# A change to a kernel

A Trainium2 kernel in raw Bass. Each change is traced through the code before it is run; then its result is given, and at the end why.

## The inputs

From the reference program:

~~~python
kernel_name = 'mk_audio_tower_d1_tok_aud1d1024_r4_7cfa3a'
~~~

The reference program's inputs, by name, type and shape:

~~~text
x: float32 [64, 2048]
L0_tok_W_h: float32 [32, 1024]
L0_tok_b_h: float32 [1024]
L0_tok_W_o: float32 [1024, 256]
L0_tok_b_o: float32 [256]
L0_tok_W_r: float32 [32, 256]
L0_tok_b_r: float32 [256]
L0_ffn_wqkv: float32 [2, 256, 1536]
L0_ffn_q_scale: float32 [2, 64]
L0_ffn_k_scale: float32 [2, 64]
L0_ffn_wo: float32 [2, 512, 256]
L0_ffn_ln_g: float32 [2, 256]
L0_ffn_ln_b: float32 [2, 256]
L0_ffn_w1: float32 [2, 256, 1364]
L0_ffn_b1: float32 [2, 1364]
L0_ffn_w2: float32 [2, 682, 256]
L0_ffn_b2: float32 [2, 256]
~~~

## The kernel

This version passes the check below. Parts that the changes do not touch are left out, as marked.

~~~python
from contextlib import ExitStack
import numpy as np
import concourse.bass as bass
from concourse import mybir
F32 = mybir.dt.float32
F32R = mybir.dt.float32r
BF16 = mybir.dt.bfloat16
ALU = mybir.AluOpType
ACT = mybir.ActivationFunctionType
AX_X = mybir.AxisListType.X
P = 128
ROWS, LENGTH = 64, 2048
PATCH = 16
TOKENS = LENGTH // PATCH
D = 256
KD = D // P
MID = 1024
KM = MID // P
IH, IHD = 16, 16
HEADS, HD = 8, 64
INNER = HEADS * HD
KI = INNER // P
HID = int(D * 4 * 2 / 3)
# ... lines 24 to 27 left out
DEPTH = 2
GROUP = 4
GROUPS = ROWS // GROUP
GT = GROUP * TOKENS
STACK = 3 * PATCH + 2 * (PATCH + 2)
EPS = 1e-5
MASKED = -1e30
def need(eng, sem, n):
    if not isinstance(n, int) or n > 0:
        eng.wait_ge(sem, n)
def take_wait(dve, scratch):
    dve.memset(scratch, 0.0)
class Memory:
    def __init__(self, nc, ctx, stage):
        self.nc, self.ctx, self.stage, self.sems = nc, ctx, stage, []
    def sb(self, name, shape, dt=F32):
        return self.ctx.enter_context(self.nc.sbuf_tensor(f"{self.stage}_{name}", shape, dt))
    def psum(self, name, shape, dt=F32):
        return self.ctx.enter_context(self.nc.psum_tensor(f"{self.stage}_{name}", shape, dt))
    def sem(self, name):
        s = self.nc.alloc_semaphore(f"{self.stage}_{name}")
        self.sems.append(s)
        return s
# ... lines 51 to 53 left out
def constants(nc, m):
    return {
        "ident": m.sb("ident", [P, P]),
# ... lines 57 to 59 left out
        "neg_half": m.sb("neg_half", [P, IH]),
    }
def split(dve, hi, lo, src, count, n):
    dve.tensor_copy(hi, src).then_inc(count, 1)
    dve.wait_ge(count, n + 1)
    dve.tensor_tensor(lo, src, hi.bitcast(F32), ALU.subtract).then_inc(count, 1)
def min_int(n, bound):
    return min(n, bound) if isinstance(n, int) else n
def run_eights(eng, count, depth, body, loop=True):
    head = -(-(depth + 2) // 8) * 8 if loop else count
    for t in range(head):
        body(t, t // 8, t % 8, lambda lag: 0 <= t - lag < count)
    if loop:
        with eng.Fori(head // 8, count // 8) as i:
            for u in range(8):
                body(8 * i + u, i, u, lambda lag: True)
    for t in range(count, count + depth):
        body(t, t // 8, t % 8, lambda lag: 0 <= t - lag < count)
def turn_slot(i, u, lag, size):
    return 8 // size * i + (u - lag) // size, (u - lag) % size
def front(nc, c, weights, tables, x, W_h, b_h, W_o, b_o, W_r, b_r, h_out, n_out):
# ... lines 81 to 87 stand in the diff
        x_stack = m.sb("x_stack", [P, 2, GROUP, STACK], F32R)
        w_stack = m.sb("w_stack", [STACK, NW], F32R)
        wo_hi = m.sb("wo_tok_hi", [P, KM, D], F32R)
        wo_lo = m.sb("wo_tok_lo", [P, KM, D], F32R)
        xT = m.sb("xT", [STACK, 2, GT], F32R)
# ... lines 93 to 99 stand in the diff
        mv = n.sb("mv", [P, 4, 2])
        eps = n.sb("eps", [P, 1])
        zero = n.sb("zero", [P, 1])
        var = n.sb("var", [P, 1])
        rstd = n.sb("rstd", [P, 4])
        v1 = n.sb("v1", [P, 4, IH, W])
# ... lines 106 to 110 left out
        E = n.sb("E", [P, 2, 4, 512])
        outT = n.sb("outT", [P, 4, P])
        rsum = n.sb("rsum", [P, IH])
        att = n.sb("att", [P, 2, IH, IHD])
        h2 = n.sb("h2", [P, 4, D])
# ... lines 116 to 121 left out
        n2 = n.sb("n2", [P, 4, D])
        with ExitStack() as only_start:
# ... lines 124 to 127 left out
            wo = ms.sb("wo_tok", [P, KM, D])
            wo_half = ms.sb("wo_half", [P, KM, D])
# ... lines 130 to 135 left out
        ps_out = ps_five.rearrange("p (h d) -> p h d", d=W)
        ps_hid = banks[:, 6]
        ps_h = banks[:, 7, 0:D]
        x_in = [m.sem("x_in0"), m.sem("x_in1")]
        w_clear, win_in, wo_in, win_split, wo_halved, wo_split, stacked, ones_set = [m.sem(k) for k in (
            "w_clear", "win_in", "wo_in", "win_split", "wo_halved", "wo_split", "stacked", "ones_set")]
        x_hi, x_lo, xT_ps, xT_ready, xT_used = [m.sem(k) for k in ("x_hi", "x_lo", "xT_ps", "xT_ready", "xT_used")]
        hid_ps, tanh_done, hid_done, hi_done, lo_done, h_ps, h_done = [m.sem(k) for k in (
            "hid_ps", "tanh_done", "hid_done", "hi_done", "lo_done", "h_ps", "h_done")]
        cleared, made, pads, sel_made = [m.sem(k) for k in ("cleared", "made", "pads", "sel_made")]
        stored = [n.sem(f"st{k}") for k in range(4)]
        s = {k: n.sem(k) for k in (
            "stat", "aggr", "eps", "rstd", "norm", "cT_ps", "cT_ready", "S_ps", "max_done", "mT_ps", "mT_ready",
            "shifted", "exp_done", "outT_ps", "outT_ready", "out_ps", "recip", "att_done", "h2_done", "stat2",
# ... lines 150 to 153 left out
        with nc.Block() as block:
            @block.sync
            def _(sp):
# ... lines 157 to 169 left out
                def body(t, i, u, on):
                    if on(0) and u % 4 == 0 and not (isinstance(t, int) and t < 8):
# ... lines 172 to 174 left out
                    if isinstance(t, int) and t == 8:
                        tables.load(sp)
                    if on(STORE):
                        _, slot = turn_slot(i, u, STORE, 4)
                        b = t - STORE
# ... lines 180 to 183 left out
                run_eights(sp, ROWS, STORE, body)
# ... lines 185 to 187 left out
            def _(pool):
                pool.memset(c["ident"][:], 0.0).then_inc(cleared, 1)
                pool.memset(x_stack[:].bitcast(F32), 1.0).then_inc(ones_set, 1)
                pool.wait_ge(cleared, 1)
                pool.affine_select(out=c["ident"][:], in_=c["ident"][:], compare_op=ALU.not_equal, fill=1.0, base=0,
# ... lines 193 to 196 left out
                pool.memset(zero[:], 0.0).then_inc(pads, 1)
                for ap, value in ((centre[:], -1.0 / TOKENS), (sel[:], 0.0), (c["ident_b"][:], 0.0),
                                  (c["causal"][:], 0.0), (c["neg_half"][:], -0.5)):
# ... lines 200 to 216 left out
                pool.wait_ge(stacked, 64)
                pool.wait_ge(wo_split, 2)
                pool.wait_ge(pads, 5)
                def cast(t, i, u, half):
                    b = 2 * (t - 4) + half
# ... lines 222 to 228 stand in the diff
                                       ALU.subtract).then_inc(lo_done, 1)
                def body(t, i, u, on):
                    if on(5):
                        cast(t - 1, i + (u - 1) // 8, (u - 1) % 8, 1)
                    if on(DONE):
                        b, (turn, slot) = t - DONE, turn_slot(i, u, DONE, 4)
                        need(pool, s["att_done"], b + 1)
                        need(pool, stored[slot], 32 * turn)
                        pool.tensor_tensor(h2[:, slot], att[:, slot % 2].rearrange("p h d -> p (h d)"),
                                           h[:, (u - DONE) % 8], ALU.add).then_inc(s["h2_done"], 1)
                    if on(STAT):
                        b, (_, slot) = t - STAT, turn_slot(i, u, STAT, 4)
                        need(pool, s["aggr"], b + 1)
                        need(pool, s["rstd"], b)
                        pool.tensor_tensor(var[:], mv[:, slot, 1:2], eps[:], ALU.add).then_inc(s["eps"], 1)
                        need(pool, s["eps"], b + 1)
                        need(pool, s["norm"], b - 3)
                        pool.tensor_tensor(rstd[:, slot:slot + 1], var[:], c["neg_half"][:, 0:1], ALU.pow
# ... lines 247 to 249 left out
                    if on(DONE):
                        b, (turn, slot) = t - DONE, turn_slot(i, u, DONE, 4)
                        need(pool, s["aggr2"], b + 1)
                        need(pool, s["rstd2"], b)
                        pool.tensor_tensor(var2[:], mv2[:, slot, 1:2], eps[:], ALU.add).then_inc(s["eps2"], 1)
                        need(pool, s["eps2"], b + 1)
                        need(pool, s["n2_done"], b - 3)
                        pool.tensor_tensor(rstd2[:, slot:slot + 1], var2[:], c["neg_half"][:, 0:1], ALU.pow
                                           ).then_inc(s["rstd2"], 1)
                        need(pool, s["rstd2"], b + 1)
                        need(pool, s["n2_ready"], b)
                        pool.tensor_tensor(prod2[:], mv2[:, slot, 0:1], rstd2[:, slot:slot + 1], ALU.mult
                                           ).then_inc(s["prod2"], 1)
# ... lines 263 to 273 stand in the diff
                act.activation(wo_half[:], wo[:], ACT.Copy, scale=0.5).then_inc(wo_halved, 1)
                def tanh(t, half):
                    b = 2 * (t - 4) + half
                    need(act, hid_ps, b + 1)
                    need(act, hid_done, b - 1)
                    act.activation(th[:, half], ps_hid, ACT.Tanh, scale=0.5).then_inc(tanh_done, 1)
                def body(t, i, u, on):
                    if on(STAT):
                        b = t - STAT
                        need(act, h_ps, b + 1)
                        need(act, s["h2_done"], b - 7)
                        act.activation(h[:, (u - STAT) % 8], ps_h, ACT.Copy).then_inc(h_done, 1)
                    if on(STORE):
                        b, (turn, slot) = t - STORE, turn_slot(i, u, STORE, 4)
# ... lines 288 to 291 left out
                    if on(CENT):
                        b = t - CENT
                        need(act, s["cT_ps"], b + 1)
                        need(act, s["S_ps"], b - 1)
                        act.activation(cT[:, (u - CENT) % 2], ps_turn, ACT.Copy).then_inc(s["cT_ready"], 1)
# ... lines 297 to 301 left out
                    if on(SCORE):
                        b = t - SCORE
# ... lines 304 to 308 left out
                    if on(SCORE):
                        for g in range(2):
                            need(act, s["shifted"], b + 1)
                            need(act, s["outT_ps"], b - 1)
                            act.activation(E[:, (u - SCORE) % 2, 2 * g:2 * g + 2], ps_S[:, 2 * g:2 * g + 2], ACT.Exp
# ... lines 314 to 316 left out
                    if on(WEIGH):
                        b = t - WEIGH
                        need(act, s["outT_ps"], b + 1)
                        need(act, s["out_ps"], b)
                        act.activation(outT[:], ps_turn, ACT.Copy).then_inc(s["outT_ready"], 1)
                run_eights(act, ROWS, STORE, body)
            @block.vector
            def _(dve):
# ... lines 325 to 328 left out
                def silu(t, half):
# ... lines 330 to 332 left out
                    dve.scalar_tensor_tensor(hid[:, half], th[:, half], 1.0, ps_hid, ALU.add, ALU.mult
                                             ).then_inc(hid_done, 1)
                def body(t, i, u, on):
                    if isinstance(t, int) and t == 2:
                        dve.wait_ge(wo_halved, 1)
                        split(dve, wo_hi[:], wo_lo[:], wo_half[:], wo_split, 0)
                        dve.wait_ge(pads, 5)
                    if isinstance(t, int) and t == 9:
# ... lines 341 to 343 left out
                    if on(SCORE):
                        b = t - SCORE
# ... lines 346 to 349 left out
                                              ps_S[:, 2 * g:2 * g + 2].rearrange("p k (j t) -> p k j t", j=4), AX_X,
                                              ALU.max).then_inc(s["max_done"], 1)
                    if on(DONE):
                        b = t - DONE
                        need(dve, s["out_ps"], b + 1)
                        need(dve, s["att_done"], b)
# ... lines 356 to 362 stand in the diff
                        b, (_, slot) = t - STAT, turn_slot(i, u, STAT, 4)
                        need(dve, h_done, b + 1)
                        need(dve, s["aggr"], b)
                        dve.bn_stats(stats[:], h[:, (u - STAT) % 8]).then_inc(s["stat"], 1)
                        need(dve, s["stat"], b + 1)
                        need(dve, s["norm"], b - 3)
                        take_wait(dve, scratch[:])
                        dve.bn_aggr(mv[:, slot], stats[:]).then_inc(s["aggr"], 1)
                    if on(0) and u % 4 == 1:
# ... lines 372 to 377 left out
                        dve.tensor_tensor(x_stack[:, slot, :, 2 * PATCH:3 * PATCH], x_tok[:, slot],
                                          x_stack[:, slot, :, 0:PATCH].bitcast(F32), ALU.subtract).then_inc(x_lo, 1)
                    if on(4):
                        silu(t, 0)
                    if on(STAT):
                        b, (_, slot) = t - STAT, turn_slot(i, u, STAT, 4)
                        need(dve, s["rstd"], b + 1)
                        need(dve, s["outT_ps"], b - 3)
                        dve.tensor_scalar(v1[:, slot, :, 0:IHD],
                                          h[:, (u - STAT) % 8].rearrange("p (h d) -> p h d", d=IHD), mv[:, slot, 0:1],
                                          rstd[:, slot:slot + 1], ALU.subtract, ALU.mult).then_inc(s["norm"], 1)
                    if on(DONE):
                        b, (_, slot) = t - DONE, turn_slot(i, u, DONE, 4)
# ... lines 391 to 397 left out
                run_eights(dve, ROWS, STORE, body)
            @block.tensor
            def _(pe):
                pe.wait_ge(made, 1)
                def hidden(t, i, u, half):
# ... lines 403 to 407 left out
                    if isinstance(t, int) and b == 0:
# ... lines 409 to 412 left out
                def row_out(t, i, u, lo, hi):
                    b, slot, r = t - OUT, u // 4, u % 4
                    tok = slice(r * P, (r + 1) * P)
                    if lo == 0:
                        if isinstance(t, int) and b == 0:
                            pe.wait_ge(wo_split, 2)
                        need(pe, h_done, b)
                        first = pe.matmul(ps_h, xT[:, slot, tok], w_stack[:, MID:NW], start=True, stop=False)
                        if r == GROUP - 1:
                            first.then_inc(xT_used, 1)
                    for k in range(lo, hi):
                        if r == 0:
                            need(pe, lo_done, 16 * i + u // 4 * 8 - 16 + k + 1)
                        pe.matmul(ps_h, hid_hi[:, slot, k, tok], wo_hi[:, k], start=False, stop=False)
                        pe.matmul(ps_h, hid_hi[:, slot, k, tok], wo_lo[:, k], start=False, stop=False)
                        last = pe.matmul(ps_h, hid_lo[:, slot, k, tok], wo_hi[:, k], start=False, stop=(k == KM - 1))
                    if hi == KM:
                        last.then_inc(h_ps, 1)
                def body(t, i, u, on):
                    if on(SCORE):
                        b, slot = t - SCORE, (u - SCORE) % 2
                        need(pe, s["cT_ready"], b + 1)
                        need(pe, s["exp_done"], 2 * b)
                        for j in range(4):
                            for k in range(4):
                                own = slice(W * k, W * k + W)
# ... lines 439 to 444 stand in the diff
                            pe.wait_ge(pads, 5)
                            pe.wait_ge(sel_made, 4)
                        need(pe, s["norm"], b + 1)
                        need(pe, s["outT_ready"], b - 2)
                        for j in range(4):
                            last = pe.matmul(ps_turn[:, j], v1[:, slot, 4 * j:4 * j + 4].rearrange("p h d -> p (h d)"),
                                             centre[:], start=True, stop=True)
                        last.then_inc(s["cT_ps"], 1)
                    if on(0) and u % 4 == 3:
# ... lines 454 to 457 left out
                        for r in range(GROUP):
                            last = pe.transpose(ps_hid[0:STACK, r * P:(r + 1) * P], x_stack[:, u // 4, r].bitcast(F32),
                                                c["ident"][:])
                        last.then_inc(xT_ps, 1)
                    if on(OUT):
# ... lines 463 to 465 left out
                    if on(SCORE):
                        b = t - SCORE
                        need(pe, s["max_done"], 2 * b + 2)
                        need(pe, s["cT_ready"], min_int(t - CENT + 1, ROWS))
                        need(pe, s["outT_ready"], b - 1)
                        if isinstance(t, int) and b == 0:
# ... lines 472 to 474 left out
                    if on(OUT):
                        row_out(t, i, u, 4, 6)
                    if on(SCORE):
                        b = t - SCORE
                        need(pe, s["mT_ready"], b + 1)
                        for j in range(4):
                            for k in range(4):
                                own = slice(W * k, W * k + W)
                                last = pe.matmul(ps_S[:, k, j * P:(j + 1) * P], sel[own, j], topT[own], start=False,
                                                 stop=(j == 3), skip_group_check=True)
                        last.then_inc(s["shifted"], 1)
                    if on(OUT):
# ... lines 487 to 489 left out
                    if on(WEIGH):
                        b, (_, slot) = t - WEIGH, turn_slot(i, u, WEIGH, 4)
                        need(pe, s["exp_done"], 2 * b + 2)
                        need(pe, s["mT_ready"], min_int(t - SCORE + 1, ROWS))
                        need(pe, s["cT_ready"], min_int(t - CENT + 1, ROWS))
                        need(pe, s["outT_ready"], b)
                        for j in range(4):
                            for k in range(4):
                                last = pe.matmul(ps_turn[W * k:W * k + W, j], v1[:, slot, 4 * j + k],
# ... lines 499 to 512 stand in the diff
FULL = KH - 1
WHOLE = FULL * P
TAIL = 2 * FULL
NB = TAIL + 1
G_AT = 64
def run_from(eng, base, count, depth, body):
    head = -(-(depth + 2) // 4) * 4
    def peeled(t):
        body(base + t, (base + t) // 4, t % 4, lambda lag: 0 <= t - lag < count)
    for t in range(head):
        peeled(t)
    with eng.Fori(head // 4, count // 4) as i:
        for u in range(4):
            body(4 * i + (base + u), i + base // 4, u, lambda lag: True)
    for t in range(count, count + depth):
        peeled(t)
class Tables:
    def __init__(self, nc, m, q_scale, k_scale, cos, sin, ln_g, ln_b, b1):
# ... lines 531 to 534 left out
        self.g_col = m.sb("g_col", [P, DEPTH, KD])
        self.b_col = m.sb("b_col", [P, DEPTH, KD])
# ... lines 537 to 540 left out
        self.cleared, self.loaded, self.made = m.sem("tab_clear"), m.sem("tab_ld"), m.sem("tabs")
        self.columns = m.sem("col_ld")
    def clear(self, pool):
        pool.memset(self.b1_col[:], 0.0).then_inc(self.cleared, 1)
    def load(self, sp):
        slow = {"allow_slow_non_contiguous": True}
        for layer in range(DEPTH):
            for k, src in enumerate((self.q_scale, self.k_scale)):
                sp.dma_start(self.scales[:, layer, k], src[layer].partition_broadcast(P)).then_inc(self.loaded, 16)
        sp.dma_start(self.cos_t[:], self.cos).then_inc(self.loaded, 16)
        sp.dma_start(self.sin_t[:], self.sin).then_inc(self.loaded, 16)
        sp.wait_ge(self.cleared, 1)
        for layer in range(DEPTH):
# ... lines 554 to 564 left out
    def scale(self, dve):
        half = HD // 2
        dve.wait_ge(self.loaded, 16 * (2 * DEPTH + 2))
        for layer in range(DEPTH):
            scales = self.scales[:, layer]
            dve.tensor_tensor(self.cos_s[:, layer, :, 0], self.cos_t[:], scales, ALU.mult).then_inc(self.made, 1)
            for lo, hi in ((0, half), (half, 0)):
                dve.tensor_tensor(self.sin_s[:, layer, :, 0, lo:lo + half], self.sin_t[:, :, lo:lo + half],
                                  scales[:, :, hi:hi + half], ALU.mult).then_inc(self.made, 1)
class Weights:
    PIECES = KD + 1
    def __init__(self, nc, m, wqkv, wo, w1, w2, b2):
        self.wqkv, self.wo, self.w1, self.w2, self.b2 = wqkv, wo, w1, w2, b2
        self.stage = m.sb("stage", [P, KH * D])
        self.w_hi = m.sb("w_hi", [P, KD, 3 * INNER], F32R)
        self.w_lo = m.sb("w_lo", [P, KD, 3 * INNER], F32R)
        self.wo_hi = m.sb("wo_hi", [P, KI, D], F32R)
# ... lines 582 to 587 stand in the diff
        self.w1_lo = m.sb("w1_lo", [P, KD, NB, P], F32R)
        self.w2_hi = m.sb("w2_hi", [P, KH, D], F32R)
        self.w2_lo = m.sb("w2_lo", [P, KH, D], F32R)
    def clear_tail(self, pool, part):
        pool.memset(part, 0.0).then_inc(self.cleared, 1)
        self.clears += 1
        pool.wait_ge(self.cleared, self.clears)
    def load_attention(self, pool, layer, piece):
        self.wait_split(pool)
        if piece < KD:
            pool.dma_start(self.stage[:, 0:3 * INNER], self.wqkv[layer, piece * P:(piece + 1) * P]
                           ).then_inc(self.loaded, 16)
        else:
            pool.dma_start(self.stage[:, 0:KI * D].rearrange("p (k n) -> p k n", n=D),
                           self.wo[layer].rearrange("(k p) n -> p k n", p=P)).then_inc(self.loaded, 16)
        self.loads += 1
    def load_forward(self, pool, layer, piece):
        self.wait_split(pool)
        if piece < KD:
            rows = self.w1[layer, piece * P:(piece + 1) * P]
            self.clear_tail(pool, self.stage[:, TAIL * P:NB * P])
            for a in range(2):
                pool.dma_start(self.stage[:, a * WHOLE:(a + 1) * WHOLE], rows[:, a * HID:a * HID + WHOLE]
                               ).then_inc(self.loaded, 16)
                at = TAIL * P + a * G_AT
                pool.dma_start(self.stage[:, at:at + HTAIL], rows[:, a * HID + WHOLE:(a + 1) * HID]
                               ).then_inc(self.loaded, 16)
        else:
            one = G_AT + HTAIL
            tail = slice(FULL * D, KH * D)
            self.clear_tail(pool, self.stage[:, tail])
            pool.dma_start(self.stage[:, 0:FULL * D].rearrange("p (k n) -> p k n", n=D),
                           self.w2[layer, 0:WHOLE].rearrange("(k p) n -> p k n", p=P)).then_inc(self.loaded, 16)
            for at in (0, G_AT):
                pool.dma_start(self.stage[at:at + HTAIL, tail], self.w2[layer, WHOLE:HID]).then_inc(self.loaded, 16)
            pool.dma_start(self.stage[one:one + 1, tail], self.b2[layer].rearrange("(a n) -> a n", a=1)
                           ).then_inc(self.loaded, 16)
        self.loads += 4
    def wait_split(self, pool):
        if self.done[0]:
            pool.wait_ge(self.a_split, self.done[0])
# ... lines 629 to 641 stand in the diff
        pool.wait_ge(self.loaded, 16 * self.loads)
        if piece < KD:
            hi, lo = [x[:, piece].rearrange("p b n -> p (b n)") for x in (self.w1_hi, self.w1_lo)]
        else:
            hi, lo = [x[:].rearrange("p k n -> p (k n)") for x in (self.w2_hi, self.w2_lo)]
        n = 2 * (self.PIECES * layer + piece)
        src = self.stage[:, 0:NB * P if piece < KD else KH * D]
        if part == 0:
            pool.tensor_copy(hi, src).then_inc(self.f_split, 1)
        else:
            pool.wait_ge(self.f_split, n + 1)
            pool.tensor_tensor(lo, src, hi.bitcast(F32), ALU.subtract).then_inc(self.f_split, 1)
        self.done = (self.done[0], n + 2)
def layers(nc, c, w, tables, xa, xb, out, extra):
# ... lines 656 to 658 left out
    with ExitStack() as ctx:
        m = Memory(nc, ctx, "attn")
        x = m.sb("x_", [P, 2, D])
        x_res = m.sb("x_res", [P, 2, D])
        xT_hi = m.sb("xT_hi", [P, 2, KD, P], F32R)
        xT_lo = m.sb("xT_lo", [P, 2, KD, P], F32R)
# ... lines 665 to 667 left out
        rn = m.sb("rn", [P, 2, 2 * HEADS])
        neg_top = m.sb("neg_top", [P, 2, HEADS // 2])
        nbias = m.sb("nbias", [P, 2, HEADS // 2])
        sums = m.sb("sums", [P, 2, HEADS // 2])
        rsum = m.sb("rsum", [P, 2, HEADS // 2])
# ... lines 673 to 678 stand in the diff
        ps_q = banks[:, 3]
        ps_k = banks[:, 4]
        ps_s = banks[:, 5:7]
        ps_x = banks[:, 7]
        x_ld, res_ld = [m.sem("x_ld0"), m.sem("x_ld1")], [m.sem("res_ld0"), m.sem("res_ld1")]
        stored = [m.sem("st0"), m.sem("st1")]
        pads = m.sem("pads")
        s = {n: m.sem(n) for n in (
            "xT_ps", "xT_hi", "xT_lo", "qk_ps", "v_ps", "squared", "normed", "rn_done", "rot_a", "rot_b", "roped",
            "qk_done", "v_done", "q_ps", "k_ps", "qT_done", "kT_done", "s_ps", "top_done", "nbias_done", "exp_done",
            "rsum_done", "en_done", "e_ps", "et_done", "o_ps", "oT_hi", "oT_lo", "out_ps", "x_done")}
# ... lines 690 to 692 left out
        add = n.sb("add", [P, 2, GROUP, D])
# ... lines 694 to 698 left out
        yn = n.sb("xn", [P, GROUP, D])
        yg = n.sb("xg", [P, KD, GT])
        yT_hi = n.sb("xT_hi", [P, 2, KD, GT], F32R)
        yT_lo = n.sb("xT_lo", [P, 2, KD, GT], F32R)
# ... lines 703 to 705 left out
        y_new = n.sb("x_new", [P, GROUP, D])
        ps_out = [banks[:, 3, 0:D], banks[:, 4, 0:D]]
        ps_T = banks[:, 5:7]
        ps_h = [[banks[:, 0], banks[:, 1]], [banks[:, 2], banks[:, 7]]]
        y_ld = [n.sem(f"x_ld{k}") for k in range(4)]
        add_ld = [n.sem("add_ld0"), n.sem("add_ld1")]
        h_pads, y_pad, y_stored = [n.sem(k) for k in ("h_pads", "x_pad", "stored")]
        f = {k: n.sem(k) for k in (
            "stat", "aggr", "eps_done", "rstd_done", "norm", "xT_ps", "xg", "xT_hi", "xT_lo", "h_ps", "gate_done",
            "gated_done", "h_hi", "h_lo", "out_ps", "x_done", "sum_done")}
        XT_AT = 3
        ORDER = (0, 1, FULL) + tuple(range(2, FULL))
        with ExitStack() as only_attention:
# ... lines 719 to 724 left out
            qT = ma.sb("qT", [P, KI, P])
            kT = ma.sb("kT", [P, KI, P])
            E = ma.sb("E", [P, 2, HEADS // 2, P])
# ... lines 728 to 734 left out
        def shifted(ap, t):
            return ap[bass.ds(GROUP * t, GROUP), 0:P - 1, P:D].rearrange("b n f -> n b f")
# ... lines 737 to 743 left out
        def load_row(sp, layer, t, i, u):
# ... lines 745 to 749 left out
            sp.dma_start(x[1:P, u % 2, P:D], row[0:P - 1, P:D]).then_inc(x_ld[u % 2], 16)
        def attention_sync(sp, layer):
            L = layer * ROWS
            def body(t, i, u, on):
# ... lines 754 to 767 left out
        def forward_sync(sp, layer):
            G = layer * GROUPS
            y_out = out if layer == LAST else xa
            def body(t, i, u, on):
# ... lines 772 to 777 left out
                if on(2) and layer == LAST:
                    need(sp, f["sum_done"], GROUP * (t - 3))
                    sp.dma_start(add[:, u % 2], rows(extra, t - 2 - G)).then_inc(add_ld[u % 2], 16)
# ... lines 781 to 784 left out
        def group_rstd(pool, t):
            need(pool, f["eps_done"], t + 1)
            need(pool, f["norm"], GROUP * t)
            pool.tensor_tensor(rstd[:], var[:], c["neg_half"][:, 0:GROUP], ALU.pow).then_inc(f["rstd_done"], 1)
        def attention_pool(pool, layer):
            L = layer * ROWS
            def body(t, i, u, on):
                step = t - L if isinstance(t, int) else None
                if on(1):
# ... lines 794 to 797 left out
                    pool.tensor_tensor(qk[:, slot].rearrange("p a n -> p (a n)"),
                                       rot_a[:].rearrange("p a h d -> p (a h d)"),
                                       rot_b[:].rearrange("p a h d -> p (a h d)"), ALU.add).then_inc(s["roped"], 1)
                    need(pool, s["normed"], 2 * b + 2)
                    need(pool, s["exp_done"], 2 * (b - 1))
                    pool.tensor_tensor(rn[:, slot, HEADS:], ssm[:, HEADS:], c["neg_half"][:, HEADS:], ALU.pow
# ... lines 804 to 809 left out
                    pool.tensor_tensor(rn[:, slot, 0:HEADS], ssm[:, 0:HEADS], c["neg_half"][:, 0:HEADS], ALU.pow
                                       ).then_inc(s["rn_done"], 1)
                if step is not None and step <= 2 * w.PIECES:
                    if step == 1:
                        need(pool, f["out_ps"], layer * ROWS)
                    if step:
                        w.split_forward(pool, layer, (step - 1) // 2, (step - 1) % 2)
                    if step % 2 == 0 and step < 2 * w.PIECES:
# ... lines 818 to 820 left out
            run_from(pool, L, ROWS, 5, body)
        def forward_pool(pool, layer):
            G = layer * GROUPS
            def body(t, i, u, on):
                step = t - G if isinstance(t, int) else None
                if on(0) and step != 0:
                    group_rstd(pool, t)
                if layer < LAST and step is not None and step <= w.PIECES:
                    if step == 1:
                        pool.wait_ge(s["out_ps"], (layer + 1) * ROWS)
                    if step:
                        w.split_attention(pool, layer + 1, step - 1)
                    if step < w.PIECES:
                        w.load_attention(pool, layer + 1, step)
            run_from(pool, G, GROUPS, 2, body)
        def group_high(act, layer, t, u):
            for kk in range(KD):
                need(act, f["xT_ps"], KD * t + kk + 1)
                need(act, f["xT_lo"], KD * (t - 1) + kk + 1)
                act.activation(yg[:, kk], ps_T[:, kk], ACT.Identity, bias=b_col[:, layer, kk:kk + 1],
                               scale=g_col[:, layer, kk:kk + 1]).then_inc(f["xg"], 1)
            for kk in range(KD):
                need(act, f["xg"], KD * t + kk + 1)
                need(act, f["h_ps"], KH * (t - 1))
                act.activation(yT_hi[:, u % 2, kk], yg[:, kk], ACT.Copy).then_inc(f["xT_hi"], 1)
        def attention_scalar(act, layer):
            L = layer * ROWS
            def exps(t, u, r):
# ... lines 849 to 851 left out
                    need(act, s["e_ps"], 2 * b)
                for i in range(HEADS // 2):
                    h = 2 * i + r
                    last = act.activation(E[:, r, i], ps_s[:, r, i * P:(i + 1) * P], ACT.Exp,
                                          bias=nbias[:, r, i:i + 1], scale=rn[:, slot, h:h + 1],
                                          accum_out=sums[:, r, i:i + 1])
# ... lines 858 to 863 stand in the diff
                    need(act, s["xT_ps"], t + 1)
                    need(act, s["v_ps"], t - 1)
                    act.activation(xT_hi[:, u % 2].rearrange("p k n -> p (k n)"), ps_x[:, 0:D], ACT.Copy
                                   ).then_inc(s["xT_hi"], 1)
                if on(3):
                    exps(t, u, 0)
# ... lines 870 to 882 left out
                if on(4):
                    b = t - 4
                    need(act, s["o_ps"], b + 1)
                    need(act, s["out_ps"], b)
# ... lines 887 to 891 left out
                    act.activation(sq[:].rearrange("p h d -> p (h d)"), ps_qk[:].rearrange("p a n -> p (a n)"),
                                   ACT.Square).then_inc(s["squared"], 1)
                if on(3):
                    b = t - 3
                    need(act, s["o_ps"], b)
                    for r, src in ((0, ps_q), (1, ps_k)):
# ... lines 898 to 903 stand in the diff
            act.wait_ge(h_pads, 2)
            def body(t, i, u, on):
                step = t - G if isinstance(t, int) else None
                for p, k in enumerate(ORDER):
                    if on(1):
# ... lines 909 to 913 left out
                        if k < FULL:
                            act.activation(gate[:, p % 2], ps_h[p % 2][1], ACT.Gelu,
                                           bias=bias[:, FULL + k:FULL + k + 1]).then_inc(f["gate_done"], 1)
                        else:
                            g_rows = slice(G_AT, G_AT + HTAIL)
                            act.activation(gate[0:HTAIL, p % 2], ps_h[p % 2][0][g_rows], ACT.Gelu,
                                           bias=bias[g_rows, TAIL:NB]).then_inc(f["gate_done"], 1)
                        need(act, f["gated_done"], j + 1)
                        need(act, f["out_ps"], GROUP * (t - 2))
# ... lines 923 to 929 left out
            run_from(act, G, GROUPS, 2, body)
        def group_statistics(dve, t, i, u):
# ... lines 932 to 934 left out
            for r in range(GROUP):
                dve.bn_stats(stats[:, r], y[:, u, r, 0:D]).then_inc(f["stat"], 1)
# ... lines 937 to 941 left out
            dve.tensor_scalar(var[:], mv[:, :, 1], EPS, None, ALU.add).then_inc(f["eps_done"], 1)
        def group_normalise(dve, t, u):
            need(dve, f["rstd_done"], t + 1)
            need(dve, f["xT_ps"], KD * t)
            for r in range(GROUP):
                dve.tensor_scalar(yn[:, r], y[:, u, r, 0:D], mv[:, r, 0:1], rstd[:, r:r + 1],
                                  ALU.subtract, ALU.mult).then_inc(f["norm"], 1)
        def group_low(dve, t, u):
            for kk in range(KD):
                need(dve, f["xT_hi"], KD * t + kk + 1)
                dve.tensor_tensor(yT_lo[:, u % 2, kk], yg[:, kk], yT_hi[:, u % 2, kk].bitcast(F32),
                                  ALU.subtract).then_inc(f["xT_lo"], 1)
        def attention_vector(dve, layer):
# ... lines 955 to 964 left out
            def body(t, i, u, on):
                step = t - L if isinstance(t, int) else None
                if on(0):
                    need(dve, s["xT_hi"], t + 1)
                    dve.tensor_tensor(xT_lo[:, u % 2].rearrange("p k n -> p (k n)"), ps_x[:, 0:D],
                                      xT_hi[:, u % 2].rearrange("p k n -> p (k n)").bitcast(F32), ALU.subtract
                                      ).then_inc(s["xT_lo"], 1)
                if on(1):
# ... lines 973 to 977 left out
                    for lo_, hi_ in ((0, half), (half, 0)):
                        last = dve.tensor_tensor(rot_b[:, :, :, lo_:lo_ + half], ps_qkh[:, :, :, hi_:hi_ + half],
                                                 sin_s[:, layer, :, :, lo_:lo_ + half].to_broadcast(
                                                     [P, 2, HEADS, half]), ALU.mult)
                    last.then_inc(s["rot_b"], 1)
# ... lines 983 to 987 left out
                if on(5):
# ... lines 989 to 992 left out
                    dve.tensor_tensor(x_new[:, slot], ps_x[:, D:2 * D], x_res[:, slot], ALU.add).then_inc(s["x_done"], 1)
# ... lines 994 to 1012 left out
                if on(1):
# ... lines 1014 to 1016 left out
                    dve.tensor_reduce(ss[:], sq[:], AX_X, ALU.add).then_inc(s["normed"], 1)
# ... lines 1018 to 1022 left out
        def forward_vector(dve, layer):
            G = layer * GROUPS
            dve.wait_ge(h_pads, 2)
            def block_of(t, u, p):
# ... lines 1027 to 1030 left out
                dve.scalar_tensor_tensor(out=gated[0:r, p % 2], in0=ps_h[p % 2][0][0:r],
                                         scalar=b1_col[0:r, layer, at:at + 1], in1=gate[0:r, p % 2],
                                         op0=ALU.add, op1=ALU.mult).then_inc(f["gated_done"], 1)
            def low_part(t, u, p):
                k, slot, j = ORDER[p], (u - 1) % 2, KH * (t - 1) + p
                need(dve, f["h_hi"], j + 1)
                if k < FULL:
                    dve.tensor_tensor(h_lo[:, slot, k], gated[:, p % 2], h_hi[:, slot, k].bitcast(F32),
                                      ALU.subtract).then_inc(f["h_lo"], 1)
                else:
                    dve.tensor_tensor(h_tail[G_AT:G_AT + HTAIL, slot], gated[0:HTAIL, p % 2],
                                      h_tail[0:HTAIL, slot].bitcast(F32), ALU.subtract).then_inc(f["h_lo"], 1)
            def row_done(t, i, u, r):
# ... lines 1044 to 1048 left out
                if layer < LAST:
                    dve.tensor_tensor(dst, ps_out[r % 2], y[:, (u - 2) % 4, r, P:3 * P], ALU.add).then_inc(f["sum_done"], 1)
                else:
                    if r == 0:
                        need(dve, add_ld[u % 2], 16 * (2 * (i - G // 4) + (u - 2) // 2 + 1))
                    dve.tensor_tensor(dst, ps_out[r % 2], y[:, (u - 2) % 4, r, P:3 * P], ALU.add).then_inc(f["x_done"], 1)
                    need(dve, f["x_done"], j + 1 - LAST * ROWS)
                    dve.tensor_tensor(dst, dst, add[:, u % 2, r], ALU.add).then_inc(f["sum_done"], 1)
            def body(t, i, u, on):
                step = t - G if isinstance(t, int) else None
# ... lines 1059 to 1074 left out
            run_from(dve, G, GROUPS, 2, body)
        def group_turn(pe, t):
            need(pe, f["norm"], GROUP * (t + 1))
            need(pe, f["xg"], KD * t)
            for kk in range(KD):
                for r in range(GROUP):
                    last = pe.transpose(ps_T[:, kk, r * P:(r + 1) * P], yn[:, r, (1 - kk) * P:(2 - kk) * P],
                                        c["ident"][:])
                last.then_inc(f["xT_ps"], 1)
        def hidden(pe, layer, t, u, p):
            k, slot, j = ORDER[p], (u - 1) % 2, KH * (t - 1) + p
            need(pe, f["gated_done"], j - 1)
            if p == 0:
                need(pe, f["xT_hi"], KD * t)
                need(pe, f["xT_lo"], KD * t)
            if p == 1 and isinstance(t, int) and t == layer * GROUPS + 1:
                pe.wait_ge(s["x_done"], (layer + 1) * ROWS)
            for a, at in ((1, FULL + k), (0, k)) if k < FULL else ((0, TAIL),):
                dst = ps_h[p % 2][a]
                for kk in range(KD):
                    pe.matmul(dst, w.w1_hi[:, kk, at], yT_hi[:, slot, kk], start=(kk == 0), stop=False)
                    pe.matmul(dst, w.w1_hi[:, kk, at], yT_lo[:, slot, kk], start=False, stop=False)
                    last = pe.matmul(dst, w.w1_lo[:, kk, at], yT_hi[:, slot, kk], start=False,
                                     stop=(kk == KD - 1))
            last.then_inc(f["h_ps"], 1)
        def attention_tensor(pe, layer):
            L = layer * ROWS
            def project(out_, slot, cols):
                for k in range(KD):
                    pe.matmul(out_, xT_hi[:, slot, k], w.w_hi[:, k, cols], start=(k == 0), stop=False)
                    pe.matmul(out_, xT_hi[:, slot, k], w.w_lo[:, k, cols], start=False, stop=False)
                    last = pe.matmul(out_, xT_lo[:, slot, k], w.w_hi[:, k, cols], start=False, stop=(k == KD - 1))
                return last
            def body(t, i, u, on):
                step = t - L if isinstance(t, int) else None
                if on(0):
                    need(pe, x_ld[u % 2], 32 * (2 * i + u // 2 + 1))
                    need(pe, s["xT_lo"], t)
                    need(pe, s["x_done"], t - 5)
                    for k in range(KD):
                        last = pe.transpose(ps_x[:, k * P:(k + 1) * P], x[:, u % 2, k * P:(k + 1) * P], c["ident"][:])
                    last.then_inc(s["xT_ps"], 1)
# ... lines 1117 to 1123 stand in the diff
                    for j in range(2):
                        last = project(ps_qk[:, j], slot, slice(j * INNER, (j + 1) * INNER))
                    last.then_inc(s["qk_ps"], 1)
                    need(pe, s["v_done"], b)
                    need(pe, s["oT_lo"], b - 3)
                    project(ps_v[:], slot, slice(2 * INNER, 3 * INNER)).then_inc(s["v_ps"], 1)
                if step == ROWS + 4:
                    pe.wait_ge(w.f_split, 2 * w.PIECES * (layer + 1))
                    hidden(pe, layer, layer * GROUPS + 1, 1, 0)
                if on(5):
# ... lines 1134 to 1138 left out
                    out_ = ps_x[:, D:2 * D]
                    for k in range(KI):
                        pe.matmul(out_, oT_hi[:, k], w.wo_hi[:, k], start=(k == 0), stop=False)
                        pe.matmul(out_, oT_hi[:, k], w.wo_lo[:, k], start=False, stop=False)
                        last = pe.matmul(out_, oT_lo[:, k], w.wo_hi[:, k], start=False, stop=(k == KI - 1))
                    last.then_inc(s["out_ps"], 1)
                if on(2):
# ... lines 1146 to 1150 left out
                    for a, dst, done in ((0, ps_q, "q_ps"), (1, ps_k, "k_ps")):
                        for k in range(KI):
                            last = pe.transpose(dst[:, k * P:(k + 1) * P], qk[:, slot, a, k * P:(k + 1) * P],
                                                c["ident"][:])
                        last.then_inc(s[done], 1)
                if on(2):
                    need(pe, s["exp_done"], 2 * (t - 2))
                if on(4):
# ... lines 1159 to 1162 left out
                    for j in range(HEADS // 2):
                        for r in range(2):
                            h = 2 * j + r
                            last = pe.matmul(ps_v[r * HD:(r + 1) * HD, j * P:(j + 1) * P],
                                             v[:, u, h * HD:(h + 1) * HD], ET[:, r, j], start=True, stop=True)
                    last.then_inc(s["o_ps"], 1)
                if on(2):
                    b = t - 2
                    for r in range(2):
                        own = slice(r * HD, (r + 1) * HD)
# ... lines 1173 to 1179 left out
                    for j in range(HEADS // 2):
                        for r in range(2):
                            part = slice(r * HD, (r + 1) * HD)
                            last = pe.matmul(ps_s[:, r, j * P:(j + 1) * P], qT[part, j], kT[part, j], start=False,
                                             stop=True, skip_group_check=True)
                    last.then_inc(s["s_ps"], 1)
                if on(3):
                    b = t - 3
                    need(pe, s["et_done"], 2 * b)
                    for r, dst in ((0, ps_q), (1, ps_k)):
                        need(pe, s["en_done"], 2 * b + r + 1)
                        for j in range(HEADS // 2):
                            last = pe.transpose(dst[:, j * P:(j + 1) * P], E[:, r, j], c["ident"][:])
                        last.then_inc(s["e_ps"], 1)
# ... lines 1194 to 1197 left out
        def forward_tensor(pe, layer):
            G = layer * GROUPS
            def row_out(t, u, r):
# ... lines 1201 to 1211 left out
                pe.matmul(dst, h_tail[:, slot, tok], w.w2_lo[:, FULL], start=False, stop=True).then_inc(f["out_ps"], 1)
            def body(t, i, u, on):
# ... lines 1214 to 1222 left out
        with nc.Block() as block:
# ... lines 1224 to 1230 left out
            def _(pool):
                pool.memset(x[0:1, :, P:D], 0.0).then_inc(pads, 1)
# ... lines 1233 to 1269 left out
def layer_forward(nc, c, layer, ln_g, ln_b, w1, b1, w2, b2, x_in, y_out, extra):
# ... lines 1271 to 1273 left out
    with ExitStack() as ctx:
        m = Memory(nc, ctx, "weights")
        weights = Weights(nc, m, wqkv, wo, w1, w2, b2)
# ... lines 1277 to 1298 left out
def audio_tower(nc, x, W_h, b_h, W_o, b_o, W_r, b_r, wqkv, q_scale, k_scale, wo, ln_g, ln_b, w1, b1, w2, b2,
# ... lines 1300 to 1302 left out
    with ExitStack() as ctx:
# ... lines 1304 to 1306 left out
        for layer in range(DEPTH):
            last = layer == DEPTH - 1
# ... lines 1309 to 1324 left out
~~~

## The check

Each version is built for the chip and then run in the instruction-level simulator with its race detector on. The run must end, and the outputs must be finite and agree with the reference within bounds. A version can fail by a data race, a semaphore race, a deadlock, NaN or inf, wrong values, a read of memory that it has not written, or a refusal by the build. The simulator fills memory that was never written with NaN and refuses most reads of bytes that still belong to an earlier tile.

## Change 1, to the kernel above

~~~diff
--- before.py
+++ after.py
@@ -81,7 +81,7 @@
     NW = MID + D
     ROWS_W = 2 * PATCH + 2
     W = 2 * IHD
-    OUT, STAT, CENT, SCORE, WEIGH, TURN, DONE, STORE = 8, 9, 10, 11, 12, 13, 14, 15
+    OUT, STAT, CENT, SCORE, WEIGH, TURN, DONE, STORE = 8, 9, 10, 11, 12, 13, 13, 14
     with ExitStack() as ctx:
         m = Memory(nc, ctx, "tok")
         x_tok = m.sb("x_tok", [P, 2, GROUP, PATCH])
@@ -93,7 +93,6 @@
         th = m.sb("th", [P, 2, GT])
         hid = m.sb("hid", [P, 2, GT])
         h = m.sb("h", [P, 8, D])
-        idle = m.sb("idle", [P, 1])
         n = Memory(nc, ctx, "ident")
         stats = n.sb("stats", [P, 6])
         scratch = n.sb("scratch", [P, 1])
@@ -222,7 +221,6 @@
                     slot, k = (u // 4 + 1) % 2, 2 * (u % 4) + half
                     need(pool, hid_done, b + 1)
                     need(pool, h_ps, 8 * i + u // 4 * 4 - 8)
-                    pool.tensor_tensor(idle[:], zero[:], zero[:], ALU.add)
                     pool.tensor_copy(hid_hi[:, slot, k], hid[:, half]).then_inc(hi_done, 1)
                     need(pool, hi_done, b + 1)
                     pool.tensor_tensor(hid_lo[:, slot, k], hid[:, half], hid_hi[:, slot, k].bitcast(F32),
@@ -263,11 +261,8 @@
                         need(pool, s["prod2"], b + 1)
                         pool.tensor_tensor(shift2[:, slot:slot + 1], zero[:], prod2[:], ALU.subtract
                                            ).then_inc(s["n2_ready"], 1)
-                    if isinstance(t, int) and t in (ROWS + 5, ROWS + 7, ROWS + 9):
-                        piece = (t - ROWS - 5) // 2
-                        weights.load_attention(pool, 0, piece)
-                        weights.split_attention(pool, 0, piece)
-                run_eights(pool, ROWS, STORE, body)
+                    weights.attention_part(pool, t)
+                run_eights(pool, ROWS, STORE, body, loop=False)
             @block.scalar
             def _(act):
                 act.wait_ge(wo_in, 16)
@@ -356,7 +351,7 @@
                         dve.reciprocal(rsum[:], ps_out[:, :, IHD]).then_inc(s["recip"], 1)
                         need(dve, s["recip"], b + 1)
                         need(dve, s["h2_done"], b - 1)
-                        dve.tensor_tensor(att[:, u % 2], ps_out[:, :, 0:IHD],
+                        dve.tensor_tensor(att[:, (u - DONE) % 2], ps_out[:, :, 0:IHD],
                                           rsum[:].unsqueeze(2).to_broadcast([P, IH, IHD]), ALU.mult
                                           ).then_inc(s["att_done"], 1)
                     if on(STAT):
@@ -439,6 +434,14 @@
                                 last = pe.matmul(ps_S[:, k, j * P:(j + 1) * P], cT[own, slot, j], cT[own, slot, j],
                                                  start=(j == 0), stop=False, skip_group_check=True)
                         last.then_inc(s["S_ps"], 1)
+                    if on(TURN):
+                        b = t - TURN
+                        need(pe, s["outT_ready"], b + 1)
+                        need(pe, s["att_done"], b)
+                        for j in range(4):
+                            last = pe.transpose(ps_out[:, 4 * j:4 * j + 4].rearrange("p h d -> p (h d)"), outT[:, j],
+                                                c["ident"][:])
+                        last.then_inc(s["out_ps"], 1)
                     if on(CENT):
                         b, (_, slot) = t - CENT, turn_slot(i, u, CENT, 4)
                         if isinstance(t, int) and b == 0:
@@ -499,14 +502,6 @@
                                                  E[:, slot % 2, k, j * P:(j + 1) * P], start=True, stop=True,
                                                  skip_group_check=True)
                         last.then_inc(s["outT_ps"], 1)
-                    if on(TURN):
-                        b = t - TURN
-                        need(pe, s["outT_ready"], b + 1)
-                        need(pe, s["att_done"], b)
-                        for j in range(4):
-                            last = pe.transpose(ps_out[:, 4 * j:4 * j + 4].rearrange("p h d -> p (h d)"), outT[:, j],
-                                                c["ident"][:])
-                        last.then_inc(s["out_ps"], 1)
                 run_eights(pe, ROWS, STORE, body, loop=False)
         m.end()
         n.end()
@@ -582,6 +577,7 @@
         self.wo_lo = m.sb("wo_lo", [P, KI, D], F32R)
         self.loaded, self.cleared = m.sem("loaded"), m.sem("cleared")
         self.a_split, self.f_split = m.sem("a_split"), m.sem("f_split")
+        self.a_high, self.a_low, self.parts = m.sem("a_high"), m.sem("a_low"), 0
         self.loads, self.clears = 0, 0
     def forward_home(self, m):
         self.w1_hi = m.sb("w1_hi", [P, KD, NB, P], F32R)
@@ -629,13 +625,31 @@
         if self.done[1]:
             pool.wait_ge(self.f_split, self.done[1])
     done = (0, 0)
+    def attention_part(self, pool, t):
+        for piece, first, parts in ((0, 14, 12), (1, 29, 12), (KD, 44, KI * D // P)):
+            if t == first - 2:
+                need(pool, self.a_low, self.parts)
+                self.load_attention(pool, 0, piece)
+            if first <= t < first + parts:
+                if t == first:
+                    pool.wait_ge(self.loaded, 16 * self.loads)
+                if piece < KD:
+                    hi, lo = self.w_hi[:, piece], self.w_lo[:, piece]
+                else:
+                    hi, lo = [x[:].rearrange("p k n -> p (k n)") for x in (self.wo_hi, self.wo_lo)]
+                cols = slice((t - first) * P, (t - first + 1) * P)
+                pool.tensor_copy(hi[:, cols], self.stage[:, cols]).then_inc(self.a_high, 1)
+                self.parts += 1
+                pool.wait_ge(self.a_high, self.parts)
+                pool.tensor_tensor(lo[:, cols], self.stage[:, cols], hi[:, cols].bitcast(F32), ALU.subtract
+                                   ).then_inc(self.a_low, 1)
     def split_attention(self, pool, layer, piece):
         pool.wait_ge(self.loaded, 16 * self.loads)
         if piece < KD:
             hi, lo = self.w_hi[:, piece], self.w_lo[:, piece]
         else:
             hi, lo = [x[:].rearrange("p k n -> p (k n)") for x in (self.wo_hi, self.wo_lo)]
-        n = 2 * (self.PIECES * layer + piece)
+        n = 2 * piece
         split(pool, hi, lo, self.stage[:, 0:KI * D if piece == KD else 3 * INNER], self.a_split, n)
         self.done = (n + 2, self.done[1])
     def split_forward(self, pool, layer, piece, part):
@@ -673,6 +687,7 @@
         oT_hi = m.sb("oT_hi", [P, KI, P], F32R)
         oT_lo = m.sb("oT_lo", [P, KI, P], F32R)
         x_new = m.sb("x_new", [P, 2, D])
+        ask = m.sb("ask", [P, 1])
         banks = c["banks"]
         ps_qk = banks[:, 0:2]
         ps_v = banks[:, 2]
@@ -858,6 +873,8 @@
                 last.then_inc(s["exp_done"], 1)
             def body(t, i, u, on):
                 step = t - L if isinstance(t, int) else None
+                if step == 0 and layer:
+                    act.activation(ask[:], c["neg_half"][:, 0:1], ACT.Exp)
                 if step == ROWS + 3:
                     group_high(act, layer, layer * GROUPS, 0)
                 if on(0):
@@ -898,6 +915,8 @@
                         need(act, s["e_ps"], 2 * b + r + 1)
                         act.activation(ET[:, r].rearrange("p i n -> p (i n)"), src[:], ACT.Copy
                                        ).then_inc(s["et_done"], 1)
+                if step == ROWS + 4:
+                    act.activation(ask[:], c["neg_half"][:, 0:1], ACT.Gelu)
             run_from(act, L, ROWS, 5, body)
         def forward_scalar(act, layer):
             G = layer * GROUPS
@@ -1117,7 +1136,10 @@
                 if on(1):
                     b, slot = t - 1, (u - 1) % 2
                     if step == 1:
-                        pe.wait_ge(w.a_split, 2 * w.PIECES * (layer + 1))
+                        if layer == 0:
+                            pe.wait_ge(w.a_low, w.parts)
+                        else:
+                            pe.wait_ge(w.a_split, 2 * w.PIECES)
                     need(pe, s["xT_hi"], b + 1)
                     need(pe, s["xT_lo"], b + 1)
                     need(pe, s["squared"], b)
~~~

### Trace

**Step 1. The hunks.**
- Stage constants: DONE 14→13 (now equal to TURN) and STORE 15→14.
- `idle` tile and its add before the `hid_hi` copy: removed.
- Pool body: the t = 69/71/73 loads and splits give way to `weights.attention_part(pool, t)`, with `loop=False`.
- `att` write index: `u % 2` → `(u - DONE) % 2`.
- PE: the TURN block (`ps_out`, `outT`, `out_ps`) moves from after WEIGH to just after the SCORE matmuls.
- `Weights`: new semaphores `a_high`, `a_low` and counter `parts`; `split_attention` uses `n = 2 * piece`.
- `ask` [P,1] in SBUF, with two ScalarE activations (Exp, Gelu).
- PE wait at step 1: `a_low` for layer 0, `a_split >= 6` for layer 1.

**Step 2. Loop heads.** Depth 14 gives `head = -(-16 // 8) * 8 = 16`; before, 17 gave 24. The loop runs i = 2..7 and the tail t = 64..77. Do special trips escape the peeled part? The printed ones are t = 2, 8 and 9, all below 16. Can a symbolic wait go negative at t = 16? ScalarE STAT has b = 7, so `h2_done, b - 7` is 0. DVE STAT has b = 7, so `b - 3` is 4. DVE DONE has b = 3, so `h2_done` waits for 2. For STORE, `turn_slot(2,0,14,4)` gives turn 4 + (-4) = 0 and slot 2, matching b = 2. None is negative. ScalarE lines 288 to 291 and SP lines 180 to 183 are not printed.

**Step 3. Indices after the DONE shift.** Row b at t = b + 13 writes `att[:, b % 2]`. Pool reads `att[:, slot % 2]` with slot b % 4, the same half. The old `u % 2` would now be wrong, and the hunk changes it. The overwrite of that half waits `h2_done, b - 1`, so row b-2 has been consumed. Pool reads `h[:, (u - DONE) % 8]`, which is b % 8. Its next write, for row b+8, is at t = b + 17 and waits `h2_done` for b + 1.

**Step 4. Does the moved TURN deadlock?** At PE trip t, SCORE(t-11) waits for `cT_ready` from ScalarE trip t-1 and `exp_done` from trip t-1. TURN(t-13) needs `outT_ready >= t-12`. That comes from ScalarE's WEIGH at the end of trip t-1, fed by the PE's WEIGH at the end of trip t-1. It also needs `att_done >= t-13`, from DVE trip t-1. DVE DONE at t then needs `out_ps >= t-12`, issued by the PE before CENT, hidden or OUT work in trip t. First trip t = 13: `outT_ready >= 1` comes from ScalarE t = 12. Last trip t = 76: `outT_ready >= 64` comes from t = 75. There is no cycle.

**Step 5. Buffers around TURN.** `outT` is single. ScalarE's WEIGH for row b waits `out_ps, b`; the TURN of row b-1 is issued earlier in the same trip. `ps_out` is refilled only after `att_done, b`, so DVE has read the previous row. For `ps_turn`, CENT at t waits `outT_ready >= t-12`, hence row t-13 is copied out, and WEIGH waits `cT_ready` and `mT_ready` as before. The moved block takes two waits with it. WEIGH still waits `outT_ready, b` itself, so nothing later lost a guard.

**Step 6. Pool order and store distance.** Pool's DONE add waits `stored[slot] >= 32*turn`, the store of row b-4 at trip t-3. DVE's second statistics stand after its DONE multiply (lines 391 to 397 are not printed), and pool waits `aggr2` late in its trip. DONE to STORE stays one trip apart. Pool with ints keeps correct slots: t = 13 gives turn 2 + (-2) = 0, slot 0.

**Step 7. Removing `idle`.** The add read `zero` and wrote a tile no printed line reads. The `need` lines for `hid_done` and `h_ps` still stand before the `hid_hi` copy. No data order depended on it.

**Step 8. `attention_part`.** Piece 0 loads at t = 12 with parts at 14..25; piece 1 loads at 27 with parts at 29..40; piece 2 loads at 42 with parts at 44..51. Widths are 12*128 = 1536 and 8*128 = 1024, exactly 3*INNER and KI*D. Stage reuse: t = 27 waits `a_low >= 12` and t = 42 waits `a_low >= 24`. Each subtraction follows `a_high >= parts`, so its copy has also finished. `loaded` thresholds are 16, 32 and 48, one outstanding load each. All trips are Python ints because pool is unrolled. A second load cannot satisfy a previous load's wait. The final `parts` is 32.

**Step 9. Is the stage protected when the forward loads start?** `done` is now (0, 0) after the front, so `wait_split` waits for nothing before layer 0's first `load_forward`. The last attention part read columns 896:1024 at t = 51. `load_forward` first runs `clear_tail`, a pool memset followed by a wait on `cleared`. The Trainium skill's GPSIMD page says each core proceeds to instruction N+1 after its share of N, and completion requires all eight cores. The memset's completion therefore follows the earlier reads on every core. Pool trips 52..77 also contain waits on later pool results such as `eps2` and `prod2`. The DMA write is behind those reads.

**Step 10. Layer accounting.** PE layer 0 waits `a_low >= 32`. That last increment implies every `a_high`, so both `w_hi` and `w_lo` are complete. Layer 1 splits count `a_split` from 0: waits at 1, 3, 5, final 6, equal to `2 * w.PIECES`. `load_attention` for layer 1 waits for `f_split >= 6` through `done[1]`, then `a_split` 2 and 4. Layer 1's `load_forward` sees `done[0] = 6`. Overwriting `w_hi` follows `out_ps >= (layer + 1) * ROWS`. The two new semaphores belong to `Weights`, not to the front's `m` or `n`, whose `end` calls follow the front.

**Step 11. `ask`.** Input `neg_half[:, 0:1]` is SBUF fp32, filled with -0.5 in the front; Exp and Gelu give finite results. ScalarE may write SBUF. Its writes occur at step 68 of each layer and step 0 of layer 1, on one strict-FIFO engine with many waits between. No printed line reads `ask`. The tile adds a few bytes; the total cannot be formed from the printed lines.

**Step 12. Weighing.** No printed step leads to a fault. The riskiest access is the first forward load into `stage` with `done[0] = 0`; the `pool.wait_ge(self.cleared, self.clears)` in `clear_tail` closes it. The next is `att` parity, closed by `(u - DONE) % 2`. Remaining doubt lies in unprinted lines that may carry the old lag parity, and in space. The forecast is a pass.

Verdict before the run: it passes the check (chance of passing: 82 in 100).

### Result

The version passed the check. It also gave the right result on a Trainium2 chip.

## Why change 1 passed

A near version read memory that it had not written, or went out of bounds:

~~~text
RuntimeError: Attempt to read data for sbuf tensor ident_att (id: 48) accessed memory that's uninitialized
~~~

From that version to this one:

~~~diff
--- before.py
+++ after.py
@@ -352,5 +352,5 @@
                         need(dve, s["recip"], b + 1)
                         need(dve, s["h2_done"], b - 1)
-                        dve.tensor_tensor(att[:, u % 2], ps_out[:, :, 0:IHD],
+                        dve.tensor_tensor(att[:, (u - DONE) % 2], ps_out[:, :, 0:IHD],
                                           rsum[:].unsqueeze(2).to_broadcast([P, IH, IHD]), ALU.mult
                                           ).then_inc(s["att_done"], 1)
~~~

The easiest place to break is the parity of `att`. Pool reads `att[:, slot % 2]` with `slot` from `turn_slot(i, u, DONE, 4)`, which is b % 4, so it reads half b % 2. With DONE at 14 the old index `u % 2` gave the same half, because 14 is even. This change sets DONE to 13, and `u % 2` would then be (b + 13) % 2, the other half. `att[:, (u - DONE) % 2]` gives b % 2 for any lag.

The near version kept `att[:, u % 2]`. At t = 13, u is 5 and b is 0: VectorE writes half 1, `att_done` reaches 1, and Pool reads half 0, which nothing has written. The message names tensor `ident_att` as uninitialized, and that index is the only line that differs. It names no instruction, so the Pool add into `h2` at b = 0 is the likely reader. The semaphore count is met either way; it orders the two instructions but says nothing about which half was written.

The rule comes from the code (writer and reader must derive one slot from the row), and the message confirms it. The near version on a chip: not run.

The trace in hindsight. The forecast was right. Step 3 decided it: "The old `u % 2` would now be wrong, and the hunk changes it."
- Step 2, "The printed ones are t = 2, 8 and 9", is false: the printed `b == 0` tests also fire at t = 4 (`hidden`), t = 10 (CENT) and t = 11 (SCORE), all below 16 and on the PE, which is unrolled.
- Step 9, "Pool trips 52..77 also contain waits" on `eps2` and `prod2`, is false: `on(DONE)` last holds at t = 76.

Neither changes a conclusion. Step 12 ranked `stage` above `att` parity, while the near run shows parity to be a fault that does occur. The pass settles the doubts about space and unprinted lags for the checker. Steps 2 and 6 left unprinted store and statistics lines open.

To carry over. When a pipeline lag changes by an odd number, check every double-buffer index written from the bare trip (`u % 2`) against the reader's index, with the first row's numbers; a met semaphore does not show that the right half was written.
